# A change to a kernel

A Trainium2 kernel in raw Bass. Each change is traced through the code before it is run; then its result is given, and at the end why.

## The inputs

From the reference program:

~~~python
kernel_name = 'mk_seq_postln_d2_jaxref_r8_f1d74d'
~~~

The reference program's inputs, by name, type and shape:

~~~text
L0_attn_hidden_states: float32 [2, 2048, 128]
L0_attn_conv_w: float32 [128, 4]
L0_attn_Wq: float32 [128, 64]
L0_attn_Wk: float32 [128, 64]
L0_attn_Wv: float32 [128, 128]
L0_attn_Wb: float32 [128, 4]
L0_attn_Wg: float32 [128, 128]
L0_attn_norm_w: float32 [32]
L0_attn_Wo: float32 [128, 128]
L0_ffn_gate_w: float32 [128, 8]
L0_ffn_w1: float32 [8, 128, 512]
L0_ffn_b1: float32 [8, 512]
L0_ffn_w2: float32 [8, 512, 128]
L0_ffn_b2: float32 [8, 128]
L1_attn_wq_w: float32 [128, 128]
L1_attn_wq_b: float32 [128]
L1_attn_wk_w: float32 [128, 128]
L1_attn_wk_b: float32 [128]
L1_attn_wv_w: float32 [128, 128]
L1_attn_wv_b: float32 [128]
L1_attn_wo_w: float32 [128, 128]
L1_attn_wo_b: float32 [128]
L1_ffn_Wr: float32 [128, 8]
L1_ffn_br: float32 [8]
L1_ffn_W1: float32 [8, 128, 256]
L1_ffn_W3: float32 [8, 128, 256]
L1_ffn_W2: float32 [8, 256, 128]
~~~

## The kernel

This version passes the check below. Parts that the changes do not touch are left out, as marked.

~~~python
from contextlib import ExitStack
import concourse.bass as bass
from concourse import mybir
F32 = mybir.dt.float32
U32 = mybir.dt.uint32
I32 = mybir.dt.int32
ALU = mybir.AluOpType
ACT = mybir.ActivationFunctionType
AX = mybir.AxisListType
P = 128
B, L, D = 2, 2048, 128
BLOCKS = B * L // P
PER = BLOCKS // B
H, DK, DV = 4, 16, 32
QK = H * DK
CH = 32
SUB = 16
NC = P // CH
KC = 3
WID = 2 * QK + 2 * D + H
RW = DV + DK
E = 8
# ... lines 23 to 35 left out
def run_steps(eng, steps, step):
    step(0, True, False)
    with eng.Fori(1, steps - 1) as t:
# ... lines 39 to 41 left out
GROUPS = B * PER // 4
QKW = 2 * QK
MAGIC = 1597463007.0
def blocks_of(g):
    n = (g % B) * PER + 4 * (g // B)
# ... lines 47 to 64 left out
def stage_project(nc, io, sb):
    with ExitStack() as st:
# ... lines 67 to 72 left out
        x, vk, kq, kqT, gk, gateT, mb, ident = (sb[n] for n in ("r", "vk", "kq", "kqT", "gk", "gateT", "mb", "ident"))
# ... lines 74 to 84 left out
        cau4, sub8, cau = tmp("cau4", [P, NC, CH]), tmp("sub8", [P, NC, 2]), tmp("cau", [P, CH])
# ... lines 86 to 88 left out
        const, masks = sem("p_const"), sem("p_masks")
# ... lines 90 to 99 left out
        with nc.Block(no_gpsimd_drain=True) as block:
# ... lines 101 to 115 left out
            def _(pool):
# ... lines 117 to 132 left out
                keep_where(cau4[:, :, :], 0, [[-CH, NC], [0, CH]], 1)
                keep_where(cau4[:, :, :], 0, [[CH, NC], [1, CH]], -1)
                keep_where(sub8[:, :, :], 0, [[-CH, NC], [-SUB, 2]], 1)
                keep_where(sub8[:, :, :], SUB - 1, [[CH, NC], [SUB, 2]], -1)
                keep_where(ones_h[:, :], 0, [[-DV, H]], 1)
                keep_where(ones_h[:, :], DV - 1, [[DV, H]], -1)
                def scale_rows(g):
                    s = blocks_of(g)
                    pool.wait_ge(g_sb, 2 * g + 2)
                    pool.tensor_tensor(ga[:, :, :, :], steps_of(gk, g)[:, :, :, 0:SUB], spread(mb[:, s, :, 0], SUB), ALU.mult).then_inc(a_step, 1)
                    pool.tensor_tensor(gb[:, :, :, :], steps_of(gk, g)[:, :, :, SUB:CH], spread(mb[:, s, :, 1], SUB), ALU.mult).then_inc(a_step, 1)
# ... lines 144 to 148 left out
                for g in range(GROUPS + 2):
# ... lines 150 to 161 left out
                    if 1 <= g <= GROUPS:
                        pool.wait_ge(normed, g)
                        pool.tensor_copy(steps_of(vk, g - 1)[:, :, :, DV:RW], kqn[(g - 1) % 2][:, :, 0, :, 0:DK]).then_inc(k_copied, 1)
# ... lines 165 to 167 left out
            def _(pe):
# ... lines 169 to 200 left out
                def scores(g, pair):
# ... lines 202 to 205 left out
                    for k in range(4):
                        n = blocks_of(g).start + k
                        for c in range(NC):
# ... lines 209 to 232 left out
            def _(act):
# ... lines 234 to 241 left out
                def copy_scores(g, pair):
                    act.wait_ge(f_ps, 2 * g + pair + 1)
                    act.activation(steps_of(gk, g)[:, :, 2 * pair:2 * pair + 2], psF[:, :, 0:4 * 2 * CH].rearrange("p i (k a l) -> p k i a l", k=4, a=2)[:, :, :, 0],
# ... lines 245 to 247 left out
                for g in range(GROUPS + 2):
# ... lines 249 to 256 left out
                    if g < GROUPS:
# ... lines 258 to 267 left out
                        act.activation(steps_of(vk, g)[:, :, :, 0:DV], psV[:, :, :].rearrange("p n (h c) -> p n h c", h=H), ACT.Copy).then_inc(v_done, 1)
                        act.wait_ge(gate_ps, g + 1)
                        act.activation(gateT[:, span_of(g)], psG[:, :], ACT.Silu).then_inc(gate_done, 1)
                    if 1 <= g <= GROUPS:
                        act.wait_ge(normed, g)
                        act.activation(steps_of(kq, g - 1)[:, :, :, 0:DK], kqn[(g - 1) % 2][:, :, 0, :, 0:DK], ACT.Copy).then_inc(k_copied, 1)
# ... lines 274 to 281 left out
            def _(dve):
# ... lines 283 to 308 left out
                def mask_scores(g, pair):
                    dve.wait_ge(g_sb, 2 * g + pair + 1)
                    for i in range(2):
                        ins = nc.vector.tensor_tensor(steps_of(kq, g)[:, :, 2 * pair + i, DK:RW], psF[:, i, 0:4 * 2 * CH].rearrange("p (k a l) -> p k a l", k=4, a=2)[:, :, 1],
# ... lines 313 to 317 left out
                nc.vector.tensor_reduce(eye[:, :], ident[:, :].rearrange("p (c l) -> p l c", c=NC), AX.X, ALU.add).then_inc(masks, 1)
# ... lines 319 to 324 left out
                    if g + 1 < GROUPS:
                        convolve(g + 1)
                    if g < GROUPS:
                        normalise(g)
                    if g >= 2:
                        mask_scores(g - 2, 0)
                        mask_scores(g - 2, 1)
def stage_invert(nc, io, sb):
    SU = CH // SUB
    with ExitStack() as st:
        def tmp(name, shp):
            return st.enter_context(nc.sbuf_tensor(name, shp, F32))
        def sem(name):
            return take(nc, name)
        A, T, TT = tmp("i_A", [P, SU, SUB, H, SUB]), tmp("i_T", [P, SU, H, SUB, SUB]), tmp("i_TT", [P, SU, SUB, H, SUB])
        A2 = tmp("i_A2", [P, SU, H, SUB, SUB])
        prod = tmp("i_prod", [P, SU * H * 64])
        a_turned = sem("a_turned")
        a_in, t_set, step, turned, stored, back = (sem(n) for n in ("a_in", "t_set", "i_step", "turned", "i_stored", "i_back"))
        a_view, t_view = (t[:, :, :, :, :].rearrange("p s h i j -> p (s h) i j") for t in (A2, T))
        by_head = [A[:, s].rearrange("p i h j -> p h i j") for s in range(SU)]
        with nc.Block(no_gpsimd_drain=True) as block:
            @block.sync
            def _(sp):
                sp.dma_start(A[:, :, :, :, :].rearrange("p s i h j -> p (s i h j)"), io["a_dram"].rearrange("(p i) c -> p (i c)", i=CH)).then_inc(a_in, 16)
                t_out = io["t_dram"].rearrange("(p s j) c -> p s (j c)", s=SU, j=SUB)
                sp.wait_ge(turned, SU)
                sp.dma_start(t_out, TT[:, :, :, :, :].rearrange("p s j h i -> p s (j h i)")).then_inc(stored, 16)
                sp.wait_ge(stored, 16)
                sp.dma_start(sb["tinv"][:, :, :], io["t_dram"].rearrange("(n p) c -> p n c", p=P)).then_inc(back, 16)
                sp.wait_ge(back, 16)
            @block.gpsimd
            def _(pool):
                pool.memset(T[:, :, :, :, :], 0.0).then_inc(t_set, 1)
                pool.wait_ge(t_set, 1)
                pool.memset(T[:, :, :, :, :].rearrange("p s h i j -> p (s h) (i j)")[:, :, 0:SUB * SUB:SUB + 1], 1.0).then_inc(t_set, 1)
            @block.scalar
            def _(act):
                act.wait_ge(a_in, 16)
                act.activation(A2[:, 0], by_head[0], ACT.Copy).then_inc(a_turned, 1)
                act.wait_ge(step, 2 * (SUB - 1))
                act.activation(TT[:, 0], T[:, 0].rearrange("p h i j -> p j h i"), ACT.Copy).then_inc(turned, 1)
            @block.vector
            def _(dve):
                dve.wait_ge(a_in, 16)
                nc.vector.tensor_copy(A2[:, 1], by_head[1]).then_inc(a_turned, 1)
                dve.wait_ge(a_turned, SU)
                dve.wait_ge(t_set, 2)
                for m in range(SUB - 1):
                    rows, cols = SUB - 1 - m, m + 1
                    shape = [P, SU * H, rows, cols]
                    pr = prod[:, 0:SU * H * rows * cols].rearrange("p (g i j) -> p g i j", g=SU * H, i=rows)
                    if m:
                        dve.wait_ge(step, 2 * m)
                    nc.vector.tensor_tensor(pr, a_view[:, :, m + 1:, m:m + 1].broadcast_to(shape),
                                            t_view[:, :, m:m + 1, 0:cols].broadcast_to(shape), ALU.mult).then_inc(step, 1)
                    dve.wait_ge(step, 2 * m + 1)
                    nc.vector.tensor_tensor(t_view[:, :, m + 1:, 0:cols], t_view[:, :, m + 1:, 0:cols], pr, ALU.subtract).then_inc(step, 1)
                dve.wait_ge(step, 2 * (SUB - 1))
                nc.vector.tensor_copy(TT[:, 1], T[:, 1].rearrange("p h i j -> p j h i")).then_inc(turned, 1)
def stage_delta(nc, io, sb):
    with ExitStack() as st:
        def tmp(name, shp):
            return st.enter_context(nc.sbuf_tensor(name, shp, F32))
        def sem(name):
            return take(nc, name)
        def bank(name, shp):
            return st.enter_context(nc.psum_tensor(name, shp, F32))
        vk, kq, kqT, gk, mb, tinv, oT = (sb[n] for n in ("vk", "kq", "kqT", "gk", "mb", "tinv", "oT"))
        mask_s, eye = sb["mask_s"], sb["eye"]
        vk_now, kq_now, gk_now = tmp("vk_now", [P, B * H, RW]), tmp("kq_now", [P, B * H, RW]), tmp("gk_now", [P, B * H, CH])
        tb = [tmp(f"tb{i}", [P, B, H, 2, SUB]) for i in range(2)]
        y0, zz, uw = (tmp(n, [P, B * H * RW + CH]) for n in ("y0", "zz", "uw"))
        on = [tmp(f"on{i}", [P, NC, B, 2 * CH]) for i in range(2)]
        mt, qe = tmp("mt", [P, NC, B, CH]), tmp("qe", [P, B, NC, CH])
        S = tmp("S", [P, NC, B, DV])
        psY, psZ = bank("d_psY", [P, B * H, RW]), bank("d_psZ", [P, B * H, RW])
        psC, psS, psO = bank("d_psC", [P, NC, 512]), bank("d_psS", [P, B, DV]), bank("d_psO", [P, B, P])
        vk_in, kq_in, gk_in, y_ps, y_sb, z_ps, z_sb, w_ps, uw_done, c_ps, on_done, mt_done, qe_done, s_ps, s_sb, o_ps, o_done, const = (
            sem(n) for n in ("vk_in", "kq_in", "gk_in", "y_ps", "y_sb", "z_ps", "z_sb", "w_ps", "uw_done", "c_ps", "on_done",
# ... lines 405 to 410 stand in the diff
            return slice(c * CH, c * CH + DK)
        def wide(t):
            return t[:, 0:B * H * RW].rearrange("p (h c) -> p h c", c=RW)
# ... lines 414 to 435 stand in the diff
                    for i, used in ((0, y_ps), (1, w_ps)):
                        if t:
                            pool.wait_ge(used, t)
                        for b in range(B):
                            n = t + b * PER
# ... lines 441 to 446 stand in the diff
                    for bh in range(B * H):
                        for c in range(NC):
# ... lines 449 to 458 stand in the diff
                def across(t):
                    pe.wait_ge(gk_in, 16 * t + 16)
                    pe.wait_ge(y_sb, t + 1)
                    pe.sem_inc(passed, 1)
                    for bh in range(B * H):
                        for c in range(NC):
                            mm = nc.tensor.matmul(psZ[row(c), bh], gk_now[key(c), bh], y0[key(c), bh * RW:(bh + 1) * RW], start=True, stop=True)
                    mm.then_inc(z_ps, 1)
                def second(t):
                    pe.wait_ge(expanded[1], t + 1)
# ... lines 469 to 481 stand in the diff
                        bh, at = b * H + h, (b * H + h) * RW
                        for c in range(NC):
                            nc.tensor.matmul(psC[row(h), c, b * P:b * P + RW], uw[row(c), at + DV:at + DV + CH], kq_now[row(c), bh],
                                             start=True, stop=True)
                        for c in range(NC):
                            nc.tensor.matmul(psC[row(h), c, b * P + RW + CH:b * P + RW + 2 * CH], uw[row(c), at:at + DV], kq_now[row(c), bh, DK:RW],
                                             start=True, stop=True)
                        for c in range(NC):
                            mm = nc.tensor.matmul(psC[row(h), c, b * P + RW:b * P + RW + CH], kq_now[row(c), bh, 0:CH], uw[row(c), at:at + DV],
                                                  start=True, stop=True)
                    if b == B - 1:
                        mm.then_inc(c_ps, 1)
                def scan(t, c):
                    pe.wait_ge(s_sb, NC * t + c + 1)
                    if c == 0:
                        pe.wait_ge(mt_done, t + 1)
                    pe.sem_inc(passed, 1)
                    for b in range(B):
                        for h in range(H):
                            mm = nc.tensor.matmul(psS[row(h), b], mt[key(h), c, b], S[key(h), c, b], start=True, stop=True)
                    mm.then_inc(s_ps, 1)
                    if c == 0:
                        pe.wait_ge(qe_done, t + 1)
                        pe.wait_ge(o_done, t + 1)
                        pe.sem_inc(passed, 1)
                    for b in range(B):
# ... lines 508 to 574 stand in the diff
                        state(t - 2, 1)
                        state(t - 2, 2)
# ... lines 577 to 592 stand in the diff
                        q = kqT[:, t - 1:t + PER:PER, 1].rearrange("p b (c l) -> p c b l", c=NC)
                        nc.vector.tensor_tensor(qe[:, :, :, :].rearrange("p b c l -> p c b l"), q, c_out[:, :, :, DK:RW], ALU.subtract)\
                            .then_inc(qe_done, 1)
def stage_close_delta(nc, io, sb, w, v, router, w_in, v_in, router_in):
    with ExitStack() as st:
        def tmp(name, shp):
            return st.enter_context(nc.sbuf_tensor(name, shp, F32))
        def sem(name):
            return take(nc, name)
        def bank(name, shp):
            return st.enter_context(nc.psum_tensor(name, shp, F32))
        oT, gateT, r, ident, ones_h = (sb[n] for n in ("oT", "gateT", "r", "ident", "ones_h"))
        wo, wn, nw = tmp("c_wo", [H * DV, D]), tmp("c_wn", [H * DV, D]), tmp("c_nw", [P, 1])
        sq, og, oo = ([tmp(f"c_{n}{i}", [P, 512]) for i in range(2)] for n in ("sq", "og", "oo"))
        wide = [tmp(f"c_wide{i}", [P, 4, H, DV]) for i in range(2)]
        ms, rs, nt = (tmp(f"c_{n}", [P, BLOCKS, H]) for n in ("ms", "rs", "nt"))
        psM = [bank(f"c_psM{i}", [P, 4, H]) for i in range(2)]
        psB, psO = [bank(f"c_psB{i}", [P, 512]) for i in range(2)], [bank(f"c_psO{i}", [P, 4, D]) for i in range(2)]
        o_in, router_set, squared, m_ps, m_sb, guess, root, spread_ps, gated, scaled, o_ps, r_done, wn_done = (sem(f"c_{n}") for n in (
            "o_in", "router_set", "squared", "m_ps", "m_sb", "guess", "root", "spread_ps", "gated", "scaled", "o_ps", "r_done", "wn_done"))
        widened = sem("c_widened")
        def channels(t, g):
            return t[:, span_of(g)]
        o_flat = oT[:, :, :].rearrange("p b l -> p (b l)")
        with nc.Block(no_gpsimd_drain=True) as block:
            @block.sync
            def _(sp):
                sp.dma_start(wo[:, :], io["L0_Wo"][:, :]).then_inc(o_in, 16)
                for h in range(H):
                    sp.dma_start(nw[h * DV:(h + 1) * DV, :], io["L0_norm_w"].rearrange("(n a) -> n a", a=1)).then_inc(o_in, 16)
                sp.wait_ge(router_set, 1)
                for to, name in zip(router, ("L0_ffn_gate_w", "L1_ffn_Wr")):
                    sp.dma_start(to[:, 0:E], io[name][:, :]).then_inc(router_in, 16)
                sp.dma_start(w["wa"][:, :, :], io["L0_ffn_w1"].rearrange("e d f -> d e f")).then_inc(w_in, 16)
                sp.dma_start(w["wb"][:, :, :], io["L0_ffn_w2"].rearrange("e (f p) d -> p (e f) d", p=P)).then_inc(w_in, 16)
                sp.dma_start(w["b2"][:, :, :], io["L0_ffn_b2"].unsqueeze(0).broadcast_to([P, E, D])).then_inc(w_in, 16)
                for i, name in enumerate(("L1_ffn_W1", "L1_ffn_W3")):
                    f = io[name].shape[2]
                    sp.dma_start(v["wac"][:, :, i * f:(i + 1) * f], io[name].rearrange("e d f -> d e f")).then_inc(v_in, 16)
                sp.dma_start(v["wb"][:, :, :], io["L1_ffn_W2"].rearrange("e (f p) d -> p (e f) d", p=P)).then_inc(v_in, 16)
                sp.wait_ge(o_in, 16 * (H + 1))
            @block.scalar
            def _(act):
                def widen(g):
                    act.wait_ge(root, NEWTON * g + NEWTON)
                    if g >= 2:
                        act.wait_ge(spread_ps, g - 1)
                    act.activation(wide[g % 2][:, :, :, :], spread(rs[:, blocks_of(g), :], DV), ACT.Copy).then_inc(widened, 1)
                for g in range(GROUPS):
                    if g >= 2:
                        act.wait_ge(m_ps, g - 1)
                    act.activation(sq[g % 2][:, :], channels(o_flat, g), ACT.Square).then_inc(squared, 1)
                    if g:
                        widen(g - 1)
                widen(GROUPS - 1)
            @block.gpsimd
            def _(pool):
                def gate(g):
                    if g >= 2:
                        pool.wait_ge(scaled, g - 1)
                    pool.tensor_tensor(og[g % 2][:, :], channels(o_flat, g), channels(gateT, g), ALU.mult).then_inc(gated, 1)
                for i in range(2):
                    ins = pool.memset(router[i][:, :], 0.0)
                ins.then_inc(router_set, 1)
                gate(0)
                for g in range(GROUPS):
                    s = blocks_of(g)
                    pool.wait_ge(guess, g + 1)
                    flat = lambda t: t[:, s, :].rearrange("p n h -> p (n h)")
                    newton(pool, flat(rs), flat(nt), flat(ms), root, NEWTON * g)
                    if g + 1 < GROUPS:
                        gate(g + 1)
            @block.tensor
            def _(pe):
                def squares(g):
                    pe.wait_ge(squared, g + 1)
                    if g >= 2:
                        pe.wait_ge(m_sb, g - 1)
                    for k in range(4):
                        mm = nc.tensor.matmul(psM[g % 2][:, k], sq[g % 2][:, k * P:(k + 1) * P], ones_h[:, :], start=True, stop=True)
# ... lines 673 to 681 left out
                def output(g):
# ... lines 683 to 687 left out
                    mm.then_inc(o_ps, 1)
# ... lines 689 to 698 left out
            def _(dve):
# ... lines 700 to 705 left out
                def scale(g):
                    dve.wait_ge(spread_ps, g + 1)
                    dve.wait_ge(gated, g + 1)
                    if g >= 2:
                        dve.wait_ge(o_ps, g - 1)
                    nc.vector.tensor_tensor(oo[g % 2][:, :], og[g % 2][:, :], psB[g % 2][:, :], ALU.mult).then_inc(scaled, 1)
                def residual(g):
                    s = blocks_of(g)
                    dve.wait_ge(o_ps, g + 1)
# ... lines 715 to 725 left out
def group(t, b):
    return bass.ds(4 * t + b * PER, 4)
def stage_norm(nc, io, sb, tag, router=None, router_in=None, routed=None, pending=()):
    ways, outs = routed if routed is not None else (0, None)
    with ExitStack() as st:
# ... lines 731 to 753 left out
        with nc.Block(no_gpsimd_drain=True) as block:
            @block.vector
            def _(dve):
                def source(t, b, k):
                    return rs[b][:, k] if ways else r[:, bass.ds(4 * t + (b * PER + k), 1)].rearrange("p a d -> p (a d)")
# ... lines 759 to 762 left out
                def step(t, first, last):
                    for b in range(B):
                        if ways:
                            dve.wait_ge(got[b], 64 * ways * t + 64 * ways)
                            if not first:
                                dve.wait_ge(n_done[b], t)
                        for w in range(ways):
                            for k in range(4):
                                at = bass.ds(4 * t + (b * PER + k), 1)
# ... lines 772 to 793 left out
                    if router is not None and not first:
# ... lines 795 to 798 left out
                    for b in range(B):
                        dve.wait_ge(l_done[b], t + 1)
                        if not first:
# ... lines 802 to 810 left out
                run_steps(dve, PER // 4, step)
                if router is not None:
                    copy_logits(PER // 4 - 1)
            @block.scalar
            def _(act):
                def step(t, first, last):
                    for b in range(B):
                        act.wait_ge(step_done[b], 4 * t + 4)
                        if not first:
# ... lines 820 to 829 left out
                run_steps(act, PER // 4, step)
            if ways:
                @block.gpsimd
                def _(pool):
                    for t in range(PER // 4):
                        for b in range(B):
                            if t:
                                pool.wait_ge(summed[b], ways * t)
                            for k in range(4):
                                for w in range(ways):
                                    n = 4 * t + b * PER + k
# ... lines 841 to 843 left out
            if router is None:
                @block.sync
                def _(sp):
                    out = io["out"].rearrange("b (t k p) d -> p b t k d", p=P, k=4)
                    with sp.Fori(0, PER // 4) as t:
# ... lines 849 to 852 left out
                    for b in range(B):
                        sp.wait_ge(sent[b], 16 * (PER // 4))
            else:
# ... lines 856 to 860 left out
                def _(pe):
                    if router_in is not None:
                        pe.wait_ge(router_in, 32)
                    def step(t, first, last):
                        for b in range(B):
                            if not first:
# ... lines 867 to 871 left out
                        for b in range(B):
                            if not first:
# ... lines 874 to 878 left out
                    run_steps(pe, PER // 4, step)
# ... lines 880 to 882 left out
PAIRS = E * (E - 1) // 2
# ... lines 884 to 897 left out
def single_experts(nc, io, sb, tag, st, banks, w_in, wa, wb, b2):
# ... lines 899 to 914 left out
    before, ones = tmp("before", [P, P], F16), tmp("ones", [P, P], F16)
# ... lines 916 to 918 left out
    count, ends, first, one = (tmp(n, [P, E]) for n in ("count", "ends", "first", "one"))
# ... lines 920 to 936 left out
    const, step, exped, weighed, selected, counted, upto_done, placed, hot, found, decoded, numbered, packed, read, stored = (sem(n) for n in (
        "const", "step", "exped", "weighed", "selected", "counted", "upto_done", "placed", "hot", "found", "decoded", "numbered", "packed",
        "read", "stored"))
    b1_in, b1_ps, b1_done, y_done = (sem(n) for n in ("b1_in", "b1_ps", "b1_done", "y_done"))
    row_in = [sem(f"row_in{i}") for i in range(ROWS)]
    x_ps, x_sb, h_ps, h_done, y_ps, z_done, statted, root, shifted, n_done = (sem(n) for n in (
        "x_ps", "x_sb", "h_ps", "h_done", "y_ps", "z_done", "statted", "root", "shifted", "n_done"))
# ... lines 944 to 1011 left out
    def tensor(pe, ready):
# ... lines 1013 to 1044 left out
        def down(g, who):
# ... lines 1046 to 1051 left out
            mm.then_inc(y_ps, 1)
# ... lines 1053 to 1064 left out
    def scalar(act, ready):
# ... lines 1066 to 1075 left out
        def gelu(g):
            who = expert(act, g)
            if g >= DEEP:
                act.wait_ge(y_ps, g - DEEP + 1)
# ... lines 1080 to 1100 left out
    def vector(dve):
# ... lines 1102 to 1124 left out
        link(v.tensor_tensor(first[:, :], ends[:, :], count[:, :], ALU.subtract))
        dve.wait_ge(placed, 1)
        link(v.scalar_tensor_tensor(picked[:, :, :], every(first[:, :], BLOCKS), float(P), ps_place.rearrange("p (n e) -> p n e", e=E),
# ... lines 1128 to 1144 left out
        def bias(g):
            dve.wait_ge(y_ps, g + 1)
# ... lines 1147 to 1199 left out
HALF_T = P // 2
ITEMS = BLOCKS // 2
def linear_attention(nc, io, sb, tag, st, banks, router):
    NH, DH = 16, 8
    G, R = 4, 4
# ... lines 1205 to 1223 left out
    S, fresh, carry_in, sc, oT = tmp("S", [P, 5, 32]), tmp("fresh", [P, 5, 32]), tmp("carry", [P, 32]), tmp("sc", [P, G, 2, R, HALF_T]), tmp("oT", [D, 2, 2, HALF_T])
# ... lines 1225 to 1230 left out
    const, w_in, b_in, w_ps, w_sb, cen, nine_ps, nine, masked = (sem(n) for n in (
        "const", "w_in", "b_in", "w_ps", "w_sb", "cen", "nine_ps", "nine", "masked"))
    xs_in, t_ps, xT_sb, q_ps, qm_sb, q_sb, i_ps, kv_ps, kv_sb, vm_sb, s_ps, sc_sb, p_ps, p_sb, o_ps, o_sb, y_ps, xb_sb, r_sb, nine_sb, squared = (
        sem(n) for n in ("xs_in", "t_ps", "xT_sb", "q_ps", "qm_sb", "q_sb", "i_ps", "kv_ps", "kv_sb", "vm_sb", "s_ps", "sc_sb", "p_ps", "p_sb",
                         "o_ps", "o_sb", "y_ps", "xb_sb", "r_sb", "nine_sb", "squared"))
# ... lines 1236 to 1246 left out
        for to, n in ((bq, "wq"), (bk, "wk"), (bo_col, "wo")):
            sp.dma_start(to[:, :], io[f"L1_{n}_b"].rearrange("(e a) -> e a", a=1)).then_inc(b_in, 16)
        for to, n in ((b_kv[:, 0], "wk"), (b_kv[:, 1], "wv"), (b_o[:, :], "wo")):
# ... lines 1250 to 1286 left out
    def gpsimd(pool):
# ... lines 1288 to 1303 left out
        def spread_v(n):
            pool.wait_ge(kv_sb, n + 1)
            if n:
                pool.wait_ge(o_ps, n)
# ... lines 1308 to 1332 left out
    def ready_tensor(pe):
# ... lines 1334 to 1336 left out
        mm.then_inc(w_ps, 1)
# ... lines 1338 to 1345 left out
    def tensor(pe):
        def turn(n, first=False):
            if first:
# ... lines 1349 to 1364 left out
        def scores(n):
            pe.wait_ge(qm_sb, n + 1)
            pe.sem_inc(passed, 1)
# ... lines 1368 to 1373 left out
            mm.then_inc(s_ps, 1)
# ... lines 1375 to 1379 left out
        def nine_of(n):
            for k in range(2):
                mm = nc.tensor.matmul(psB[:, 2 * LW + (E + 1) * k:2 * LW + (E + 1) * (k + 1)], xT[:, k * P:(k + 1) * P], w9[:, :], start=True, stop=True)
            mm.then_inc(y_ps, 1)
        def states(n):
            pe.wait_ge(kv_sb, n + 1)
            pe.sem_inc(passed, 1)
# ... lines 1387 to 1393 left out
        def carried(n):
            pe.wait_ge(p_sb, n + 1)
            pe.wait_ge(q_sb, n + 1)
            pe.sem_inc(passed, 1)
            for k in range(2):
                for j in range(2):
                    at = slice(k * P + j * HALF_T, k * P + j * HALF_T + HALF_T)
                    for g in range(G):
                        mm = nc.tensor.matmul(ps_o[j][quarter(g), HALF_T * k:HALF_T * k + HALF_T], S[quarter(g), 2 * k + j], qT[quarter(g), at],
                                              start=(k == 0), stop=False, skip_group_check=True)
            mm.then_inc(i_ps, 1)
        def within(n):
            pe.wait_ge(sc_sb, n + 1)
            pe.wait_ge(vm_sb, n * 2 + 2)
            pe.sem_inc(passed, 1)
# ... lines 1409 to 1415 left out
            mm.then_inc(o_ps, 1)
        def item(n, first, last):
            scores(n)
            pe.wait_ge(kv_sb, n + 1)
            if not first:
# ... lines 1421 to 1440 left out
        output(ITEMS - 1).then_inc(y_ps, 1)
    def scalar(act):
# ... lines 1443 to 1456 left out
        def outputs(n):
            act.wait_ge(o_ps, n + 1)
# ... lines 1459 to 1484 left out
    def ready_scalar(act):
        act.wait_ge(w_ps, 1)
# ... lines 1487 to 1494 left out
    def vector(dve):
# ... lines 1496 to 1514 left out
        def carry(n):
# ... lines 1516 to 1519 left out
            v.tensor_tensor(S[:, :, :], fresh[:, :, :], carry_in[:, :].unsqueeze(1).broadcast_to([P, 5, 32]), ALU.add).then_inc(p_sb, 1)
# ... lines 1521 to 1523 left out
            else:
                v.tensor_copy(carry_in[:, :], S[:, 4]).then_inc(sown, 1)
# ... lines 1526 to 1543 left out
        for n in range(ITEMS):
            dve.wait_ge(y_ps, n + 1)
# ... lines 1546 to 1548 left out
            dve.wait_ge(s_ps, n + 1)
# ... lines 1550 to 1559 left out
        dve.wait_ge(y_ps, ITEMS + 1)
# ... lines 1561 to 1563 left out
def stage_middle(nc, io, sb, w_in, router, wa, wb, b2):
    with ExitStack() as st:
        banks = [st.enter_context(nc.psum_tensor(f"mid_ps{i}", [P, 512], F32)) for i in range(8)]
        sb["slot"] = st.enter_context(nc.sbuf_tensor("mid_slot", [P, BLOCKS], U32))
# ... lines 1568 to 1591 left out
def stage_pairs(nc, io, sb, tag, v_in, wac, wb):
# ... lines 1593 to 1598 left out
    with ExitStack() as st:
# ... lines 1600 to 1615 left out
        before, ones = tmp("before", [P, P], F16), tmp("ones", [P, P], F16)
# ... lines 1617 to 1619 left out
        halves, ends, first, one = (tmp(n, [P, PAIRS]) for n in ("halves", "ends", "first", "one"))
# ... lines 1621 to 1639 left out
        const, b_in, step, exped, recip, w_step, weighed, selected, counted, upto_done, placed = (sem(n) for n in (
            "const", "b_in", "step", "exped", "recip", "w_step", "weighed", "selected", "counted", "upto_done", "placed"))
# ... lines 1642 to 1644 left out
        x_ps, x_sb, h_ps, silu, h_done, t_ps, t_sb, y_ps, z_step, z_done, root, shifted, n_done, sent = (sem(n) for n in (
            "x_ps", "x_sb", "h_ps", "silu", "h_done", "t_ps", "t_sb", "y_ps", "z_step", "z_done", "root", "shifted", "n_done", "sent"))
# ... lines 1647 to 1659 left out
        with nc.Block(no_gpsimd_drain=True) as block:
            @block.sync
            def _(sp):
# ... lines 1663 to 1668 left out
                for g in range(GR):
                    if g >= DEEP:
                        sp.wait_ge(y_ps, g - DEEP + 1)
# ... lines 1672 to 1734 left out
            def _(pe):
# ... lines 1736 to 1779 left out
                def down(g, who):
# ... lines 1781 to 1791 left out
                    mm.then_inc(y_ps, 1)
# ... lines 1793 to 1808 left out
            def _(act):
# ... lines 1810 to 1826 left out
                def copy_h(g):
                    act.wait_ge(t_ps, g + 1)
                    if g >= 2:
                        act.wait_ge(y_ps, g - 1)
# ... lines 1831 to 1856 left out
            def _(dve):
# ... lines 1858 to 1894 left out
                link(v.tensor_tensor(first[:, :], ends[:, :], halves[:, :], ALU.subtract))
                dve.wait_ge(placed, 1)
                for i in range(2):
                    s = slice(i * BLOCKS // 2, (i + 1) * BLOCKS // 2)
                    ins = v.scalar_tensor_tensor(picked[:, s], every(first[:, :], BLOCKS // 2), float(HALF), halves_of[i], ALU.mult, ALU.add)
# ... lines 1900 to 1931 left out
                def add(g):
                    rw = row[g % ROWS]
                    dve.wait_ge(y_ps, g + 1)
# ... lines 1935 to 1968 left out
def build(nc, io):
# ... lines 1970 to 1972 left out
    with ExitStack() as ctx:
# ... lines 1974 to 1980 left out
        with ExitStack() as steps:
            def step(name, shp):
                return steps.enter_context(nc.sbuf_tensor(name, shp, F32))
            sb["vk"], sb["kq"], sb["gk"] = step("vk", [P, PER, B, H, RW]), step("kq", [P, PER, B, H, RW]), step("gk", [P, PER, B, H, CH])
# ... lines 1985 to 2018 left out
~~~

## The check

Each version is built for the chip and then run in the instruction-level simulator with its race detector on. The run must end, and the outputs must be finite and agree with the reference within bounds. A version can fail by a data race, a semaphore race, a deadlock, NaN or inf, wrong values, a read of memory that it has not written, or a refusal by the build. The simulator fills memory that was never written with NaN and refuses most reads of bytes that still belong to an earlier tile.

## Change 1, to the kernel above

~~~diff
--- before.py
+++ after.py
@@ -405,6 +405,7 @@
                              "mt_done", "qe_done", "s_ps", "s_sb", "o_ps", "o_done", "d_const"))
         passed = sem("passed")
         expanded = [sem(f"expanded{i}") for i in range(2)]
+        LEAD, STEPS = 2, PER + 2
         def row(c):
             return slice(c * CH, (c + 1) * CH)
         def key(c):
@@ -414,22 +415,24 @@
         with nc.Block(no_gpsimd_drain=True) as block:
             @block.sync
             def _(sp):
-                sp.dma_start(vk_now[:, :, :].rearrange("p h c -> p (h c)"), vk[:, 0].rearrange("p b h c -> p (b h c)")).then_inc(vk_in, 16)
-                sp.dma_start(gk_now[:, :, :].rearrange("p h c -> p (h c)"), gk[:, 0].rearrange("p b h c -> p (b h c)")).then_inc(gk_in, 16)
-                sp.dma_start(kq_now[:, :, :].rearrange("p h c -> p (h c)"), kq[:, 0].rearrange("p b h c -> p (b h c)")).then_inc(kq_in, 16)
-                for t in range(PER):
-                    if t + 1 < PER:
-                        sp.wait_ge(y_ps, t + 1)
-                        sp.dma_start(vk_now[:, :, :].rearrange("p h c -> p (h c)"), vk[:, t + 1].rearrange("p b h c -> p (b h c)")).then_inc(vk_in, 16)
-                        sp.wait_ge(z_ps, t + 1)
-                        sp.dma_start(gk_now[:, :, :].rearrange("p h c -> p (h c)"), gk[:, t + 1].rearrange("p b h c -> p (b h c)")).then_inc(gk_in, 16)
+                for t in range(STEPS):
+                    n = min(t, PER - 1)
+                    if t:
+                        sp.wait_ge(y_ps, t)
+                    sp.dma_start(vk_now[:, :, :].rearrange("p h c -> p (h c)"), vk[:, n].rearrange("p b h c -> p (b h c)")).then_inc(vk_in, 16)
+                    if t:
+                        sp.wait_ge(z_ps, t)
+                    sp.dma_start(gk_now[:, :, :].rearrange("p h c -> p (h c)"), gk[:, n].rearrange("p b h c -> p (b h c)")).then_inc(gk_in, 16)
                     if t:
                         sp.wait_ge(c_ps, t)
-                        sp.dma_start(kq_now[:, :, :].rearrange("p h c -> p (h c)"), kq[:, t].rearrange("p b h c -> p (b h c)")).then_inc(kq_in, 16)
-                sp.wait_ge(kq_in, 16 * PER)
+                    sp.dma_start(kq_now[:, :, :].rearrange("p h c -> p (h c)"), kq[:, min(max(t - 1, 0), PER - 1)].rearrange("p b h c -> p (b h c)")).then_inc(kq_in, 16)
+                sp.wait_ge(kq_in, 16 * STEPS)
+                sp.wait_ge(gk_in, 16 * STEPS)
+                sp.wait_ge(vk_in, 16 * STEPS)
             @block.gpsimd
             def _(pool):
-                pool.memset(S[:, 0], 0.0).then_inc(const, 1)
+                pool.memset(S[:, :], 0.0).then_inc(const, 1)
+                pool.memset(qe[:, :, :, :], 0.0).then_inc(const, 1)
                 pool.memset(mt[:, :, :, :], 0.0).then_inc(const, 1)
                 pool.memset(uw[:, :], 0.0).then_inc(const, 1)
                 for t in range(PER):
@@ -441,6 +444,10 @@
                             ins = pool.tensor_tensor(tb[i][:, b], tinv[:, n].rearrange("p (h i) -> p h i", h=H).unsqueeze(2).broadcast_to([P, H, 2, SUB]),
                                                      spread(mb[:, n], SUB), ALU.mult)
                         ins.then_inc(expanded[i], 1)
+                for t in range(PER, STEPS):
+                    for i, used in ((0, y_ps), (1, w_ps)):
+                        pool.wait_ge(used, t)
+                        pool.sem_inc(expanded[i], 1)
             @block.tensor
             def _(pe):
                 def apply(i, right, out, done):
@@ -449,10 +456,9 @@
                             mm = nc.tensor.matmul(out[row(c), bh], tb[i][:, bh // H, bh % H].rearrange("p s i -> p (s i)")[row(c)],
                                                   right(bh)[row(c)], start=True, stop=True)
                     mm.then_inc(done, 1)
-                def first(t, start):
+                def first(t):
                     pe.wait_ge(vk_in, 16 * t + 16)
-                    if not start:
-                        pe.wait_ge(uw_done, t)
+                    pe.wait_ge(uw_done, t + 1)
                     pe.wait_ge(expanded[0], t + 1)
                     pe.sem_inc(passed, 1)
                     apply(0, lambda bh: vk_now[:, bh], psY, y_ps)
@@ -469,13 +475,12 @@
                     pe.wait_ge(z_sb, t + 1)
                     pe.sem_inc(passed, 1)
                     apply(1, lambda bh: zz[:, bh * RW:(bh + 1) * RW], psY, w_ps)
-                def per_chunk(t, b, start):
+                def per_chunk(t, b):
                     if b == 0:
                         pe.wait_ge(kq_in, 16 * t + 16)
-                        if not start:
-                            pe.wait_ge(on_done, t)
-                            pe.wait_ge(mt_done, t)
-                            pe.wait_ge(qe_done, t)
+                        pe.wait_ge(on_done, t + 1)
+                        pe.wait_ge(mt_done, t + 1)
+                        pe.wait_ge(qe_done, t + 1)
                         pe.wait_ge(uw_done, t + 1)
                         pe.sem_inc(passed, 1)
                     for h in range(H):
@@ -508,67 +513,59 @@
                         for h in range(H):
                             mm = nc.tensor.matmul(psO[row(h), b, row(c)], S[key(h), c, b], qe[key(h), b, c], start=True, stop=True)
                     mm.then_inc(o_ps, 1)
-                pe.wait_ge(const, 3)
-                first(0, True)
-                across(0)
-                second(0)
-                first(1, False)
-                per_chunk(0, 0, True)
-                across(1)
-                per_chunk(0, 1, True)
-                second(1)
-                with pe.Fori(2, PER) as t:
-                    first(t, False)
-                    scan(t - 2, 0)
-                    per_chunk(t - 1, 0, False)
-                    scan(t - 2, 1)
+                pe.wait_ge(const, 4)
+                with pe.Fori(0, STEPS) as t:
+                    first(t)
+                    scan(t, 0)
+                    per_chunk(t, 0)
+                    scan(t, 1)
                     across(t)
-                    per_chunk(t - 1, 1, False)
-                    scan(t - 2, 2)
+                    per_chunk(t, 1)
+                    scan(t, 2)
                     second(t)
-                    scan(t - 2, 3)
-                scan(PER - 2, 0)
-                per_chunk(PER - 1, 0, False)
-                scan(PER - 2, 1)
-                per_chunk(PER - 1, 1, False)
-                scan(PER - 2, 2)
-                scan(PER - 2, 3)
-                for c in range(NC):
-                    scan(PER - 1, c)
+                    scan(t, 3)
             @block.scalar
             def _(act):
-                for t in range(PER + 1):
+                act.sem_inc(on_done, LEAD)
+                for t in range(STEPS):
                     if t < PER:
                         act.wait_ge(y_ps, t + 1)
-                        if t:
-                            act.wait_ge(uw_done, t)
+                        act.wait_ge(uw_done, t + 1)
                         act.activation(wide(y0), psY[:, :, :], ACT.Copy).then_inc(y_sb, 1)
                         act.wait_ge(z_ps, t + 1)
                         act.activation(wide(zz), psZ[:, :, :], ACT.Copy, scale=mask_s[:, 1:2]).then_inc(z_sb, 1)
-                    if t:
-                        act.wait_ge(c_ps, t)
+                    else:
+                        act.wait_ge(y_ps, t + 1)
+                        act.sem_inc(y_sb, 1)
+                        act.wait_ge(z_ps, t + 1)
+                        act.sem_inc(z_sb, 1)
+                    if 1 <= t <= PER:
+                        act.wait_ge(c_ps, t + 1)
                         if t >= 3:
-                            act.wait_ge(s_sb, NC * (t - 2) + 1)
-                            act.wait_ge(o_done, t - 1)
+                            act.wait_ge(s_sb, NC * t + 1)
+                            act.wait_ge(o_done, t + 1)
                         act.activation(on[(t - 1) % 2][:, :, :, :], psC[:, :, 0:B * P].rearrange("p c (b l) -> p c b l", b=B)[:, :, :, RW:RW + 2 * CH], ACT.Copy)\
                             .then_inc(on_done, 1)
             @block.vector
             def _(dve):
                 def state(t, c):
-                    dve.wait_ge(s_ps, NC * t + c + 1)
+                    dve.wait_ge(s_ps, NC * (t + LEAD) + c + 1)
                     if c == 0:
-                        dve.wait_ge(on_done, t + 1)
+                        dve.wait_ge(on_done, t + LEAD + 1)
                     if NC * t + c >= NC - 1:
-                        dve.wait_ge(o_ps, NC * t + c + 2 - NC)
+                        dve.wait_ge(o_ps, NC * (t + LEAD) + c + 2 - NC)
                     nc.vector.tensor_tensor(S[:, (c + 1) % NC], psS[:, :, :], on[t % 2][:, c, :, 0:CH], ALU.add).then_inc(s_sb, 1)
                 def outputs(t):
-                    dve.wait_ge(o_ps, NC * t + NC)
+                    dve.wait_ge(o_ps, NC * (t + LEAD) + NC)
                     nc.vector.tensor_tensor(oT[:, :, t * P:(t + 1) * P].rearrange("p b (c l) -> p b c l", c=NC),
                                             psO[:, :, :].rearrange("p b (c l) -> p b c l", c=NC),
                                             on[t % 2][:, :, :, CH:2 * CH].rearrange("p c b l -> p b c l"), ALU.add).then_inc(o_done, 1)
-                dve.wait_ge(const, 3)
-                dve.sem_inc(s_sb, 1)
-                dve.sem_inc(o_done, 1)
+                dve.wait_ge(const, 4)
+                dve.sem_inc(s_sb, NC * LEAD + 1)
+                dve.sem_inc(o_done, LEAD + 1)
+                dve.sem_inc(mt_done, LEAD)
+                dve.sem_inc(qe_done, LEAD)
+                dve.sem_inc(uw_done, 1)
                 for t in range(PER + 2):
                     if t >= 2:
                         state(t - 2, 0)
@@ -577,16 +574,17 @@
                     if t < PER:
                         dve.wait_ge(w_ps, t + 1)
                         dve.wait_ge(y_sb, t + 1)
-                        if t >= 1:
-                            dve.wait_ge(c_ps, t)
+                        dve.wait_ge(c_ps, t + 1)
                         nc.vector.tensor_tensor(wide(uw), wide(y0), psY[:, :, :], ALU.subtract).then_inc(uw_done, 1)
+                    else:
+                        dve.wait_ge(w_ps, t + 1)
+                        dve.sem_inc(uw_done, 1)
                     if t >= 2:
                         state(t - 2, 3)
                         outputs(t - 2)
                     if 1 <= t <= PER:
-                        dve.wait_ge(on_done, t)
-                        if t >= 2:
-                            dve.wait_ge(o_ps, NC * (t - 1))
+                        dve.wait_ge(on_done, t + LEAD)
+                        dve.wait_ge(o_ps, NC * (t - 1 + LEAD))
                         c_out = psC[:, :, 0:B * P].rearrange("p c (b l) -> p c b l", b=B)
                         nc.vector.tensor_tensor(mt[:, :, :, 0:DK], eye[:, 0:DK].unsqueeze(1).unsqueeze(1).broadcast_to([P, NC, B, DK]),
                                                 c_out[:, :, :, 0:DK], ALU.subtract).then_inc(mt_done, 1)
~~~

### Trace

1. Hunks in diff order.
 - `LEAD, STEPS = 2, PER + 2`: 2 and 18, since PER = 4096/128/2 = 16.
 - SP: `vk_now`, `gk_now` and `kq_now` loads run 18 times, with clamped indices and three final waits.
 - Pool: `S` is zeroed whole and `qe` is also zeroed (four `const` increments). A tail loop increments `expanded[i]` for t = 16, 17.
 - PE: `first` and `per_chunk` lose `start`. The peeled prologue and epilogue become one `Fori(0, STEPS)`.
 - ACT: `on_done` is seeded with 2; `y_sb`/`z_sb` are incremented without work at t = 16, 17; thresholds shift.
 - DVE: `state`, `outputs` and the mt/qe waits shift by LEAD; five semaphores are seeded; `uw_done` gets dummy increments.

2. Which chunk does each PE trip t handle? `first/across/second(t)` handle t, `per_chunk(t)` handles t-1 and `scan(t)` handles t-2. The kq load uses `min(max(t - 1, 0), PER - 1)`: kq[0], kq[0], kq[1], ..., kq[15] at t = 16, kq[15] at t = 17. This agrees with `uw`, which DVE writes in its trip t-1. vk and gk use min(t, 15), in bounds and real through t = 15. Data alignment holds.

3. SP pacing. In trip t, SP waits `y_ps` t, `z_ps` t and `c_ps` t, all from PE trip t-1, before overwriting. Each load of a stream is issued after PE has consumed the previous one, so no two loads of one semaphore are in flight together. That matters because the Trainium skill's DMA page says a threshold may be filled early by a later DMA sharing the semaphore. Final waits are 288 = 16*18, which matches 18 loads each.

4. Do the dummy trips read unwritten bytes? Trip 0: `per_chunk(0)` reads `uw` (memset whole, tail included) and kq[0]. `scan(0)` and `scan(1)` read all four `S` slots, `mt` and `qe`. `pool.memset(S[:, :], 0.0)` covers slots 1..3 and `pool.memset(qe[:, :, :, :], 0.0)` covers qe. PE and DVE wait `const` 4, which takes all four memsets. `y0` and `zz` are written by ACT at t = 0 before `across(0)`/`second(0)`. At t = 16, 17 they and `tb` hold chunk 15's finite data. No NaN source appears.

5. Seeds for the state chain. `s_sb` starts at 4*2+1 = 9. `scan(0,0)` needs 1, `scan(1,3)` 8, `scan(2,0)` 9, `scan(2,1)` 10. DVE trip 2, `state(0,0)`, waits `s_ps` 9 (given by `scan(2,0)`) and `on_done` 3, then makes `s_sb` 10. Last: `scan(17,3)` needs 72 = 9+63, the sixty-third being `state(15,2)`. It fits.

6. Could `state(0,0)` write `S[:,1]` while `scan(1,1)` still reads it? Its o_ps guard is off for NC*t+c < 3. It waits `s_ps` 9, raised by a matmul after all of scan(1). The Trainium skill's TensorE page states that MATMULs start and complete in program order, so scan(1) is finished. Later writes wait `o_ps` NC*(t+2)+c+2-NC, exactly scan(t+1, c+1). Ordered.

7. mt and qe. Seed 2; DVE trip 1 adds to 3, trip 16 to 18. `scan(2,0)` needs 3 and `scan(17,0)` needs 18. Could DVE trip 1 overwrite the zeros while scan(1) reads them? It waits `o_ps` NC*(1-1+2) = 8, which is scan(1,3). At trip 16 it waits 68, scan(16,3). Closed.

8. psC. ACT trip 1 waits `c_ps` 2 (per_chunk(1), chunk 0) and makes `on_done` 3. DVE's mt/qe in trip 1 waits `on_done` 3, so the two readers do not share the bank at once. `per_chunk(2)` waits on_done, mt_done and qe_done at 3. Trip 17 waits 18 of each: all readers of chunk 15 are finished before the dummy write. Trips 0 and 1 overwrite only unread dummy psC.

9. Reuse of `on`. ACT at t >= 3 waits `s_sb` 4t+1 and `o_done` t+1. At t = 3 these are 13 = 9+4 and 4 = 3+1: chunk 0 finished. At t = 16: 65 and 17, chunk 13 finished, whose parity equals that of chunk 15. Good.

10. psO: `scan(2,0)` needs o_done 3 (seed 3); `scan(3,0)` needs 4, after `outputs(0)`. Final need is 18 = 3+15. `outputs(t)` waits NC*(t+2)+4, the end of that scan.

11. psY, y0, uw. `first(t)` waits `uw_done` t+1 (seed 1), so DVE has read psY of trip t-1. ACT writes `y0` under the same threshold. DVE writes `uw` after `c_ps` t+1, when per_chunk(t) has read the old one. `second(t)` waits `z_sb`, which in ACT's FIFO follows the y0 copy from psY. psZ: PE waited `z_sb` t in second(t-1) before across(t).

12. Can a sequencer-only increment overtake a pending engine increment? For `uw_done`, DVE trip 16 waits `w_ps` 17, from second(16), after first(16) waited `uw_done` 17; the earlier increments have landed. ACT trip 16 waits `y_ps` 17, after across(15) waited `y_sb` 16; `z_ps` 17 follows second(15)'s `z_sb` 16. Pool's tail waits `y_ps` 16 and `w_ps` 16, after PE took `expanded` at 16. Seeds precede any engine increment of their semaphore. No ambiguous wait.

13. Deadlock walk, trip t = 5. first(5): uw_done 6 from DVE trip 4. scan(5,0): s_sb 21, from state(2,3) in DVE trip 4. per_chunk(5,0): on_done, mt_done and qe_done 6 from trip 4. scan(5,1..2) wait for state(3,0..1), early in DVE trip 5. second(5) precedes scan(5,3), which waits state(3,2). DVE's uw write then waits w_ps 6 and c_ps 6, both already issued; state(3,3) follows scan(5,3). No cycle. In trip 17, first(17) needs uw_done 18 (DVE trip 16 dummy), `expanded` 18 (Pool tail) and vk_in 288: all arrive.

14. Weighing. New operands are memsets in SBUF and semaphore increments on engines that already use them; PSUM and SBUF allocations do not grow. The riskiest new access is DVE's first write of mt/qe against the dummy scan(1) reads, closed by `dve.wait_ge(o_ps, NC * (t - 1 + LEAD))`. Left-out lines between `second` and the `uw` write hold only unchanged text. The forecast is a pass.

Verdict before the run: it passes the check (chance of passing: 88 in 100).

### Result

The version passed the check. It also gave the right result on a Trainium2 chip.

## Why change 1 passed

A near version failed with a semaphore race:

~~~text
SemaphoreRace: Activation (I-2426) increments semaphore 153:z_sb from 16 to 18 and is not ordered after PE (I-2231)'s wait for it >= 16, which can be met by Activation (I-2420) (incremented it to 16) and also by this update: on hardware the wait may pass after either.
~~~

From that version to this one:

~~~diff
--- before.py
+++ after.py
@@ -445,7 +445,8 @@
                                                      spread(mb[:, n], SUB), ALU.mult)
                         ins.then_inc(expanded[i], 1)
-                for i, used in ((0, y_ps), (1, w_ps)):
-                    pool.wait_ge(used, PER)
-                    pool.sem_inc(expanded[i], STEPS - PER)
+                for t in range(PER, STEPS):
+                    for i, used in ((0, y_ps), (1, w_ps)):
+                        pool.wait_ge(used, t)
+                        pool.sem_inc(expanded[i], 1)
             @block.tensor
             def _(pe):
@@ -527,5 +528,5 @@
             def _(act):
                 act.sem_inc(on_done, LEAD)
-                for t in range(PER + 1):
+                for t in range(STEPS):
                     if t < PER:
                         act.wait_ge(y_ps, t + 1)
@@ -534,8 +535,10 @@
                         act.wait_ge(z_ps, t + 1)
                         act.activation(wide(zz), psZ[:, :, :], ACT.Copy, scale=mask_s[:, 1:2]).then_inc(z_sb, 1)
-                    if t == PER:
-                        act.sem_inc(y_sb, STEPS - PER)
-                        act.sem_inc(z_sb, STEPS - PER)
-                    if t:
+                    else:
+                        act.wait_ge(y_ps, t + 1)
+                        act.sem_inc(y_sb, 1)
+                        act.wait_ge(z_ps, t + 1)
+                        act.sem_inc(z_sb, 1)
+                    if 1 <= t <= PER:
                         act.wait_ge(c_ps, t + 1)
                         if t >= 3:
@@ -574,6 +577,7 @@
                         dve.wait_ge(c_ps, t + 1)
                         nc.vector.tensor_tensor(wide(uw), wide(y0), psY[:, :, :], ALU.subtract).then_inc(uw_done, 1)
-                    if t == PER:
-                        dve.sem_inc(uw_done, STEPS - PER)
+                    else:
+                        dve.wait_ge(w_ps, t + 1)
+                        dve.sem_inc(uw_done, 1)
                     if t >= 2:
                         state(t - 2, 3)
~~~

The near version broke at the dummy increment of `z_sb` for trips 16 and 17. The near version did `act.sem_inc(z_sb, STEPS - PER)` at `t == PER` with no wait before it in that trip. The message names the pair: the Activation update from 16 to 18 is not ordered after PE's wait for >= 16, which the real copy's increment to 16 should meet. That wait is `pe.wait_ge(z_sb, t + 1)` in `second(15)`. The Trainium skill's PSUM page says a sequencer-only increment waits only for dispatch of earlier engine work, so 15 plus 2 could pass 16 while the `zz` copy is in flight. A premature read of `zz` on a chip was not run.

Here ACT first does `act.wait_ge(y_ps, t + 1)` and `act.wait_ge(z_ps, t + 1)`, then increments by 1. At t = 16 these need 17, raised by `first(16)` and `across(16)`, which PE issues after `second(15)` has taken its wait. At t = 17 the value 18 follows `second(16)`'s wait for 17. The rule, from the message, is that an increment able to meet a wait must be ordered after it, or after the increments that the wait counts, unless it is the intended one.

The tails of `uw_done` and `expanded` follow the same pattern through `w_ps` and `y_ps`.

The trace in hindsight. The forecast was right. Step 12 decided it: it asked whether a sequencer-only increment can overtake a pending one and closed `y_sb`, `z_sb`, `uw_done` and `expanded` with the waits in the tails. Step 14 ranked the mt/qe write as the riskiest access, though the near run shows the `z_sb` tail is where a small edit breaks. Step 14's remark on left-out lines was not needed. The run settles the zeroed dummy reads, the seeds and the deadlock walk for the simulator, and the chip result agrees.

To carry over. When a loop is padded with dummy trips fed by bare semaphore increments, check that each increment waits on something the consumer raises only after taking its previous wait on that semaphore, or is ordered after the increments which that wait counts.
